# Reordered layer-0 cross-attention pipeline: instruction order of the vector and tensor engine loop bodies

A Trainium2 kernel in raw Bass, reviewed for correctness before it was run.

## The reference

~~~python
import numpy as np
import jax
import jax.numpy as jnp
def _softmax(x, axis=-1):
    return jax.nn.softmax(x, axis=axis)
def _gelu(x):
    return jax.nn.gelu(x, approximate=True)
def _silu(x):
    return jax.nn.silu(x)
def _sigmoid(x):
    return jax.nn.sigmoid(x)
def _layernorm(x, axis=-1, eps=1e-05):
    m = jnp.mean(x, axis=axis, keepdims=True)
    v = jnp.var(x, axis=axis, keepdims=True)
    return (x - m) / jnp.sqrt(v + eps)
def _scatter_add(tgt, idx, src, axis=0):
    return tgt.at[idx].add(src)
def _segment_sum(src, seg, n):
    return jax.ops.segment_sum(src, seg, n)
kernel_name = 'mk_xattn_ffn_d2_seqx_r8_2e4a65'
def setup_inputs(seed: int=0):
    np.random.seed(seed)
    _w = jnp.asarray
    def _rec_inputs():
        import jax
        import jax.numpy as jnp
        _rk = jax.random.key(seed)
        x = -0.000125 + 0.9999 * jax.random.normal(jax.random.fold_in(_rk, 1), (16, 128, 128), jnp.float32)
        _lenS = 128 - jax.random.randint(jax.random.fold_in(_rk, 7), (16,), 0, max(1, 128 // 4) + 1, jnp.int32)
        _lenS2 = 128 - jax.random.randint(jax.random.fold_in(_rk, 8), (16,), 0, max(1, 128 // 4) + 1, jnp.int32)
        _ctx_768P = jax.random.normal(jax.random.fold_in(_rk, 11), (16, 16, 96), jnp.float32)
        _ctx_768c = jax.random.dirichlet(jax.random.fold_in(_rk, 511), 0.3 * jnp.ones((16,), jnp.float32), (16, 128))
        _ctx_768t = jnp.einsum('bsk,bkd->bsd', _ctx_768c, _ctx_768P)
        _ctx_768t = _ctx_768t * jax.lax.rsqrt(jnp.mean(jnp.square(_ctx_768t)) + 1e-12) * 0.953939
        ctx_768 = 0.00272024 + 0.999456 * (_ctx_768t + 0.3 * jax.random.normal(jax.random.fold_in(_rk, 611), (16, 128, 96), jnp.float32))
        return (x, ctx_768)
    x, ctx_768 = _rec_inputs()
    def _L0_xattn_setup():
        import jax, jax.numpy as jnp
        import numpy as np
        N_HEADS = 16
        DIM_EMBED = 128
        DIM_CROSS = 96
        DIM_HEAD = DIM_EMBED // N_HEADS
        key = jax.random.key(seed)
        ks = jax.random.split(key, 10)
        B, Sq, Sk = (8, 512, 77)
        s_e = 1.0 / np.sqrt(DIM_EMBED)
        s_c = 1.0 / np.sqrt(DIM_CROSS)
        return {'x': jax.random.normal(ks[0], (B, Sq, DIM_EMBED), jnp.float32), 'y': jax.random.normal(ks[1], (B, Sk, DIM_CROSS), jnp.float32), 'wq': jax.random.normal(ks[2], (DIM_EMBED, DIM_EMBED), jnp.float32) * s_e, 'bq': jax.random.normal(ks[3], (DIM_EMBED,), jnp.float32) * 0.01, 'wk': jax.random.normal(ks[4], (DIM_CROSS, DIM_EMBED), jnp.float32) * s_c, 'bk': jax.random.normal(ks[5], (DIM_EMBED,), jnp.float32) * 0.01, 'wv': jax.random.normal(ks[6], (DIM_CROSS, DIM_EMBED), jnp.float32) * s_c, 'bv': jax.random.normal(ks[7], (DIM_EMBED,), jnp.float32) * 0.01, 'wo': jax.random.normal(ks[8], (DIM_EMBED, DIM_EMBED), jnp.float32) * s_e, 'bo': jax.random.normal(ks[9], (DIM_EMBED,), jnp.float32) * 0.01}
    _L0_xattn_all = _L0_xattn_setup()
    _L0_xattn_in = {k: v for k, v in _L0_xattn_all.items() if k in ('wq', 'bq', 'wk', 'bk', 'wv', 'bv', 'wo', 'bo')}
    del _L0_xattn_all
    def _L0_ffn_setup():
        import jax, jax.numpy as jnp
        import numpy as np
        key = jax.random.key(seed)
        k1, k2, k3 = jax.random.split(key, 3)
        B, T, D, E = (4, 256, 128, 8)
        x = jax.random.normal(k1, (B, T, D), dtype=jnp.float32)
        gate_w = jax.random.normal(k2, (E, D), dtype=jnp.float32) * (1.0 / np.sqrt(D))
        bound = float(np.sqrt(6.0 / (D + D)))
        We = jax.random.uniform(k3, (E, D, D), dtype=jnp.float32, minval=-bound, maxval=bound)
        return {'x': x, 'gate_w': gate_w, 'We': We}
    _L0_ffn_all = _L0_ffn_setup()
    _L0_ffn_in = {k: v for k, v in _L0_ffn_all.items() if k in ('gate_w', 'We')}
    del _L0_ffn_all
    def _L1_xattn_setup():
        import jax, jax.numpy as jnp
        import numpy as np
        HEADS = 16
        DIM_HEAD = 64
        RANK = 32
        LORA_W = 1.0
        IPA_SCALE = 1.0
        IPA_TOKENS = 4
        SCALE = DIM_HEAD ** (-0.5)
        def _split_heads(t):
            b, n, _ = t.shape
            return t.reshape(b, n, HEADS, DIM_HEAD).transpose(0, 2, 1, 3)
        def _merge_heads(t):
            b, h, n, d = t.shape
            return t.transpose(0, 2, 1, 3).reshape(b, n, h * d)
        def _attention(q_in, k_in, v_in):
            q = _split_heads(q_in)
            k = _split_heads(k_in)
            v = _split_heads(v_in)
            s = jnp.einsum('bhid,bhjd->bhij', q, k) * SCALE
            p = jax.nn.softmax(s, axis=-1)
            o = jnp.einsum('bhij,bhjd->bhid', p, v)
            return _merge_heads(o)
        def _lora(t, down, up, alpha):
            return t @ down @ up * (LORA_W * alpha[0] / RANK)
        key = jax.random.key(seed)
        ks = jax.random.split(key, 20)
        B, N, QD, CD, ID = (8, 512, 128, 96, HEADS * DIM_HEAD)
        CTX = 77 + IPA_TOKENS
        s = 0.02
        return {'x': jax.random.normal(ks[0], (B, N, QD), jnp.float32), 'context': jax.random.normal(ks[1], (B, CTX, CD), jnp.float32), 'Wq': jax.random.normal(ks[2], (QD, ID), jnp.float32) * s, 'Wk': jax.random.normal(ks[3], (CD, ID), jnp.float32) * s, 'Wv': jax.random.normal(ks[4], (CD, ID), jnp.float32) * s, 'Wo': jax.random.normal(ks[5], (ID, QD), jnp.float32) * s, 'bo': jnp.zeros((QD,), jnp.float32), 'q_down': jax.random.normal(ks[6], (QD, RANK), jnp.float32) * s, 'q_up': jax.random.normal(ks[7], (RANK, ID), jnp.float32) * s, 'q_alpha': jnp.ones((1,), jnp.float32) * RANK, 'k_down': jax.random.normal(ks[8], (CD, RANK), jnp.float32) * s, 'k_up': jax.random.normal(ks[9], (RANK, ID), jnp.float32) * s, 'k_alpha': jnp.ones((1,), jnp.float32) * RANK, 'v_down': jax.random.normal(ks[10], (CD, RANK), jnp.float32) * s, 'v_up': jax.random.normal(ks[11], (RANK, ID), jnp.float32) * s, 'v_alpha': jnp.ones((1,), jnp.float32) * RANK, 'o_down': jax.random.normal(ks[12], (ID, RANK), jnp.float32) * s, 'o_up': jax.random.normal(ks[13], (RANK, QD), jnp.float32) * s, 'o_alpha': jnp.ones((1,), jnp.float32) * RANK, 'Wk_ipa': jax.random.normal(ks[14], (CD, ID), jnp.float32) * s, 'Wv_ipa': jax.random.normal(ks[15], (CD, ID), jnp.float32) * s}
    _L1_xattn_all = _L1_xattn_setup()
    _L1_xattn_in = {k: v for k, v in _L1_xattn_all.items() if k in ('Wq', 'Wk', 'Wv', 'Wo', 'bo', 'q_down', 'q_up', 'q_alpha', 'k_down', 'k_up', 'k_alpha', 'v_down', 'v_up', 'v_alpha', 'o_down', 'o_up', 'o_alpha', 'Wk_ipa', 'Wv_ipa')}
    del _L1_xattn_all
    def _L1_ffn_setup():
        import jax, jax.numpy as jnp
        import numpy as np
        import math
        B, S, D = (4, 256, 128)
        E, DFF = (16, 256)
        CAP_FACTOR = 2.0
        ROUTER_HIDDEN = 128
        CAPACITY = int(math.ceil(S * CAP_FACTOR / E))
        key = jax.random.key(seed)
        ks = jax.random.split(key, 6)
        def uinit(k, shape, fan_in):
            bound = math.sqrt(3.0) * math.sqrt(1.0 / 3.0) / math.sqrt(fan_in)
            return jax.random.uniform(k, shape, jnp.float32, -bound, bound)
        return {'hidden_states': jax.random.normal(ks[0], (B, S, D), jnp.float32), 'router_w1': jax.random.normal(ks[1], (D, ROUTER_HIDDEN), jnp.float32) / math.sqrt(D), 'router_w2': jax.random.normal(ks[2], (ROUTER_HIDDEN, E), jnp.float32) / math.sqrt(ROUTER_HIDDEN), 'w1': uinit(ks[3], (E, D, DFF), D), 'w2': uinit(ks[4], (E, D, DFF), D), 'w3': uinit(ks[5], (E, DFF, D), DFF)}
    _L1_ffn_all = _L1_ffn_setup()
    _L1_ffn_in = {k: v for k, v in _L1_ffn_all.items() if k in ('router_w1', 'router_w2', 'w1', 'w2', 'w3')}
    del _L1_ffn_all
    return {'x': x, 'ctx_768': ctx_768, 'L0_xattn_wq': _L0_xattn_in['wq'], 'L0_xattn_bq': _L0_xattn_in['bq'], 'L0_xattn_wk': _L0_xattn_in['wk'], 'L0_xattn_bk': _L0_xattn_in['bk'], 'L0_xattn_wv': _L0_xattn_in['wv'], 'L0_xattn_bv': _L0_xattn_in['bv'], 'L0_xattn_wo': _L0_xattn_in['wo'], 'L0_xattn_bo': _L0_xattn_in['bo'], 'L0_ffn_gate_w': _L0_ffn_in['gate_w'], 'L0_ffn_We': _L0_ffn_in['We'], 'L1_xattn_Wq': _L1_xattn_in['Wq'], 'L1_xattn_Wk': _L1_xattn_in['Wk'], 'L1_xattn_Wv': _L1_xattn_in['Wv'], 'L1_xattn_Wo': _L1_xattn_in['Wo'], 'L1_xattn_bo': _L1_xattn_in['bo'], 'L1_xattn_q_down': _L1_xattn_in['q_down'], 'L1_xattn_q_up': _L1_xattn_in['q_up'], 'L1_xattn_q_alpha': _L1_xattn_in['q_alpha'], 'L1_xattn_k_down': _L1_xattn_in['k_down'], 'L1_xattn_k_up': _L1_xattn_in['k_up'], 'L1_xattn_k_alpha': _L1_xattn_in['k_alpha'], 'L1_xattn_v_down': _L1_xattn_in['v_down'], 'L1_xattn_v_up': _L1_xattn_in['v_up'], 'L1_xattn_v_alpha': _L1_xattn_in['v_alpha'], 'L1_xattn_o_down': _L1_xattn_in['o_down'], 'L1_xattn_o_up': _L1_xattn_in['o_up'], 'L1_xattn_o_alpha': _L1_xattn_in['o_alpha'], 'L1_xattn_Wk_ipa': _L1_xattn_in['Wk_ipa'], 'L1_xattn_Wv_ipa': _L1_xattn_in['Wv_ipa'], 'L1_ffn_router_w1': _L1_ffn_in['router_w1'], 'L1_ffn_router_w2': _L1_ffn_in['router_w2'], 'L1_ffn_w1': _L1_ffn_in['w1'], 'L1_ffn_w2': _L1_ffn_in['w2'], 'L1_ffn_w3': _L1_ffn_in['w3']}
def reference(x, ctx_768, L0_xattn_wq, L0_xattn_bq, L0_xattn_wk, L0_xattn_bk, L0_xattn_wv, L0_xattn_bv, L0_xattn_wo, L0_xattn_bo, L0_ffn_gate_w, L0_ffn_We, L1_xattn_Wq, L1_xattn_Wk, L1_xattn_Wv, L1_xattn_Wo, L1_xattn_bo, L1_xattn_q_down, L1_xattn_q_up, L1_xattn_q_alpha, L1_xattn_k_down, L1_xattn_k_up, L1_xattn_k_alpha, L1_xattn_v_down, L1_xattn_v_up, L1_xattn_v_alpha, L1_xattn_o_down, L1_xattn_o_up, L1_xattn_o_alpha, L1_xattn_Wk_ipa, L1_xattn_Wv_ipa, L1_ffn_router_w1, L1_ffn_router_w2, L1_ffn_w1, L1_ffn_w2, L1_ffn_w3):
    import jax
    import jax.numpy as jnp
    def _L0_xattn_ref(x, y, wq, bq, wk, bk, wv, bv, wo, bo):
        import jax, jax.numpy as jnp
        import numpy as np
        N_HEADS = 16
        DIM_EMBED = 128
        DIM_CROSS = 96
        DIM_HEAD = DIM_EMBED // N_HEADS
        B, Sq, E = x.shape
        H, D = (N_HEADS, DIM_HEAD)
        q = (x @ wq + bq).reshape(B, Sq, H, D).transpose(0, 2, 1, 3)
        k = (y @ wk + bk).reshape(B, -1, H, D).transpose(0, 2, 1, 3)
        v = (y @ wv + bv).reshape(B, -1, H, D).transpose(0, 2, 1, 3)
        scores = jnp.einsum('bhqd,bhkd->bhqk', q, k) / jnp.sqrt(jnp.asarray(D, x.dtype))
        attn = jax.nn.softmax(scores, axis=-1)
        out = jnp.einsum('bhqk,bhkd->bhqd', attn, v)
        out = out.transpose(0, 2, 1, 3).reshape(B, Sq, E)
        return out @ wo + bo
    def _L0_ffn_ref(x, gate_w, We):
        import jax, jax.numpy as jnp
        import numpy as np
        top_k = 2
        logits = jnp.einsum('btd,ed->bte', x, gate_w)
        top_val, top_idx = jax.lax.top_k(logits, top_k)
        top_w = jax.nn.softmax(top_val, axis=-1)
        y_all = jnp.einsum('btd,edm->btem', x, We)
        x_experts = jnp.take_along_axis(y_all, top_idx[..., None], axis=2)
        out = jnp.sum(x_experts * top_w[..., None], axis=2)
        return out
    def _L1_xattn_ref(x, context, Wq, Wk, Wv, Wo, bo, q_down, q_up, q_alpha, k_down, k_up, k_alpha, v_down, v_up, v_alpha, o_down, o_up, o_alpha, Wk_ipa, Wv_ipa):
        import jax, jax.numpy as jnp
        import numpy as np
        HEADS = 16
        DIM_HEAD = 64
        RANK = 32
        LORA_W = 1.0
        IPA_SCALE = 1.0
        IPA_TOKENS = 4
        SCALE = DIM_HEAD ** (-0.5)
        def _split_heads(t):
            b, n, _ = t.shape
            return t.reshape(b, n, HEADS, DIM_HEAD).transpose(0, 2, 1, 3)
        def _merge_heads(t):
            b, h, n, d = t.shape
            return t.transpose(0, 2, 1, 3).reshape(b, n, h * d)
        def _attention(q_in, k_in, v_in):
            q = _split_heads(q_in)
            k = _split_heads(k_in)
            v = _split_heads(v_in)
            s = jnp.einsum('bhid,bhjd->bhij', q, k) * SCALE
            p = jax.nn.softmax(s, axis=-1)
            o = jnp.einsum('bhij,bhjd->bhid', p, v)
            return _merge_heads(o)
        def _lora(t, down, up, alpha):
            return t @ down @ up * (LORA_W * alpha[0] / RANK)
        q_in = x @ Wq + _lora(x, q_down, q_up, q_alpha)
        end = context.shape[1] - IPA_TOKENS
        org_ctx = context[:, :end, :]
        ipa_ctx = context[:, end:, :]
        k_in = org_ctx @ Wk + _lora(org_ctx, k_down, k_up, k_alpha)
        v_in = org_ctx @ Wv + _lora(org_ctx, v_down, v_up, v_alpha)
        out = _attention(q_in, k_in, v_in)
        ipa_k = ipa_ctx @ Wk_ipa
        ipa_v = ipa_ctx @ Wv_ipa
        out_ipa = _attention(q_in, ipa_k, ipa_v)
        out = out + IPA_SCALE * out_ipa
        return out @ Wo + bo + _lora(out, o_down, o_up, o_alpha)
    def _L1_ffn_ref(hidden_states, router_w1, router_w2, w1, w2, w3):
        import jax, jax.numpy as jnp
        import numpy as np
        import math
        B, S, D = (4, 256, 128)
        E, DFF = (16, 256)
        CAP_FACTOR = 2.0
        ROUTER_HIDDEN = 128
        CAPACITY = int(math.ceil(S * CAP_FACTOR / E))
        b, s, d = hidden_states.shape
        e = w1.shape[0]
        cap = CAPACITY
        router_logits = jax.nn.silu(hidden_states @ router_w1) @ router_w2
        expert_probs = jax.nn.softmax(router_logits.transpose(0, 2, 1), axis=-1)
        expert_weights, token_indices = jax.lax.top_k(expert_probs, cap)
        expert_weights = expert_weights / (expert_weights.sum(-1, keepdims=True) + 1e-09)
        expert_inputs = jax.vmap(lambda h, i: h[i])(hidden_states, token_indices)
        gate = jax.nn.silu(jnp.einsum('becd,edf->becf', expert_inputs, w1))
        value = jnp.einsum('becd,edf->becf', expert_inputs, w2)
        expert_out = jnp.einsum('becf,efd->becd', gate * value, w3)
        weighted = expert_out * expert_weights[..., None]
        def combine(idx, vals):
            return jnp.zeros((s, d), vals.dtype).at[idx.reshape(-1)].add(vals.reshape(-1, d))
        output = jax.vmap(combine)(token_indices, weighted)
        return output
    x = x + _L0_xattn_ref(_layernorm(x, axis=-1), ctx_768, L0_xattn_wq, L0_xattn_bq, L0_xattn_wk, L0_xattn_bk, L0_xattn_wv, L0_xattn_bv, L0_xattn_wo, L0_xattn_bo)
    x = x + _L0_ffn_ref(_layernorm(x, axis=-1), L0_ffn_gate_w, L0_ffn_We)
    x = x + _L1_xattn_ref(_layernorm(x, axis=-1), ctx_768, L1_xattn_Wq, L1_xattn_Wk, L1_xattn_Wv, L1_xattn_Wo, L1_xattn_bo, L1_xattn_q_down, L1_xattn_q_up, L1_xattn_q_alpha, L1_xattn_k_down, L1_xattn_k_up, L1_xattn_k_alpha, L1_xattn_v_down, L1_xattn_v_up, L1_xattn_v_alpha, L1_xattn_o_down, L1_xattn_o_up, L1_xattn_o_alpha, L1_xattn_Wk_ipa, L1_xattn_Wv_ipa)
    x = x + _L1_ffn_ref(_layernorm(x, axis=-1), L1_ffn_router_w1, L1_ffn_router_w2, L1_ffn_w1, L1_ffn_w2, L1_ffn_w3)
    return x
_drawn_inputs = setup_inputs
def setup_inputs(seed=0):
    import zlib
    import numpy as np
    out = dict(_drawn_inputs(seed))
    spreads = {'L1_xattn_bo': (0.0, 0.1)}
    factors = {'L0_xattn_bq': 3.415,
     'L0_xattn_bk': 8.0,
     'L1_xattn_Wq': 8.0,
     'L1_xattn_Wk': 8.0,
     'L1_xattn_q_down': 8.0,
     'L1_xattn_q_up': 8.0,
     'L1_xattn_k_down': 8.0,
     'L1_xattn_k_up': 8.0,
     'L1_xattn_v_down': 8.0,
     'L1_xattn_v_up': 8.0,
     'L1_xattn_o_down': 6.69,
     'L1_xattn_o_up': 6.362,
     'L1_xattn_Wk_ipa': 8.0,
     'L1_ffn_router_w1': 8.0,
     'L1_ffn_router_w2': 8.0,
     'L1_ffn_w1': 8.0,
     'L1_ffn_w2': 8.0,
     'L1_ffn_w3': 8.0}
    for name, (base, spread) in spreads.items():
        noise = np.random.default_rng([zlib.crc32(name.encode()), seed]).standard_normal(out[name].shape)
        drawn = base * np.exp(spread * noise) if base else spread * noise
        out[name] = jnp.asarray(drawn.astype(out[name].dtype))
    for name, factor in factors.items():
        out[name] = (out[name] * factor).astype(out[name].dtype)
    return out
~~~

## The kernel before

This version passed the check below.

Parts that the change does not touch are left out, as marked.

~~~python
from contextlib import ExitStack
import concourse.bass as bass
from concourse import mybir
F32 = mybir.dt.float32
BF16 = mybir.dt.bfloat16
I32 = mybir.dt.int32
ALU = mybir.AluOpType
ACT = mybir.ActivationFunctionType
X = mybir.AxisListType.X
B, S, D = 16, 128, 128
C = 96
H = 16
D0 = D // H
D1 = 64
ID = H * D1
RANK = 32
IPA = 4
ORG = S - IPA
E0 = 8
E1, F1 = 16, 256
EG = E1 // 4
CAP = 32
EPS = 1e-5
CH = 4
NCH = H // CH
BANK = 512
# ... lines 27 to 45 left out
def build_program(nc, T, out):
    with ExitStack() as ctx:
        def sb(name, shape, dt=F32):
            return ctx.enter_context(nc.sbuf_tensor(name, shape, dt))
        def sem(name):
            return ctx.enter_context(nc.semaphore(name))
        banks = ctx.enter_context(nc.psum_tensor("bank", [128, 8, BANK], F32))
        bank = [banks[:, n, :] for n in range(8)]
        TURN0, OUT0 = bank[0], bank[1]
        MAX0, SC0 = banks[:, 2:4, :], banks[:, 4:8, :]
        MAXB = bank[0]
        SCB = bank[1:3]
        OB = bank[3:5]
        PB = bank[5:7]
        TB = bank[7]
# ... lines 61 to 66 left out
        minus_half = sb("minus_half", [128, B])
        x_all = sb("x_all", [128, B, D])
        ctx_all = sb("ctx_all", [128, B, C])
        stats = sb("stats", [128, B, 6])
# ... lines 71 to 116 left out
        rsum0 = sb("rsum0", [128, 2, 128])
        o0T = sb("o0T", [128, 2, 128])
        hmask = sb("hmask", [128, H])
        own_row = sb("own_row", [128, CH])
# ... lines 121 to 137 left out
        bias0 = early.take([128, D])
        wo0 = early.take([128, D])
        gate_in = sb("gate_in", [E0, D])
        gateT = early.take([D, E0])
# ... lines 142 to 215 left out
        ipa_v_dram = nc.dram_tensor("ipa_v_scratch", (B, 2 * IPA, 8, D), F32, kind="Internal").ap()
# ... lines 217 to 221 left out
        A = named(sem, "a", "ctx_tr cT xn xb tr xT qkv q_sb q_bf k_sb v_sb vm km qm smax maxed negT negT_sb "
                            "score exp pv rsum o proj x_new stats")
        F = named(sem, "f", "gate_tr gateT lower xn tr xT logit step ex slot y ys0 ys1 ysum x_new stats")
        W = named(sem, "w", "turned downT alpha zeros made taken out back")
        Z = named(sem, "z", "xn tr xT q q_sb k0 k1 k0_sb k1_sb v v_sb score maxed sub exp sum rsum norm turned p_sb o o_sb "
                            "proj x_new stats ipa_score ipa_step ipa_sub ipa_exp ipa_p ipa_turn ipa_pT")
        R = named(sem, "r", "wide count xn tr xT hid h logit step ex turned slot")
        G = named(sem, "g", "xn row turned oh got xg")
        X1 = named(sem, "x", "w0 w1 w2 w3 gv silu h eo eo_act eo_dve")
        w_in = (X1.w0, X1.w1, X1.w2, X1.w3)
        Y = named(sem, "y", "sum x_new stored")
# ... lines 233 to 235 left out
        FOLDS = 16
# ... lines 237 to 241 left out
        def dve_xn(dve, Z, b, u):
            dve.tensor_scalar(xn[:, u, :], x_all[:, b, :], mv[:, b, 0:1], rstd[:, b, :],
                              ALU.subtract, ALU.mult).then_inc(Z.xn, 1)
        def dve_residual(dve, Z, t, add):
            dve.tensor_tensor(x_all[:, t, :], add, x_all[:, t, :], ALU.add).then_inc(Z.x_new, 1)
            dve.wait_ge(Z.x_new, t + 1)
        def dve_stats(dve, Z, t):
            dve.bn_stats(stats[:, t, :], x_all[:, t, :]).then_inc(Z.stats, 1)
        def experts(eng, first, body):
            first(0, 0, 0)
# ... lines 252 to 263 left out
        def _(sp):
            def load(first, end, x_done, ctx_done):
                sp.dma_start(x_all[:, first:end, :], T["x"][first:end, :, :].rearrange("b s d -> s b d")).then_inc(x_done, 16)
                sp.dma_start(ctx_all[:, first:end, :], T["ctx_768"][first:end, :, :].rearrange("b s c -> s b c"))\
                    .then_inc(ctx_done, 16)
# ... lines 269 to 273 left out
            sp.dma_start(wv0[:, :], T["L0_xattn_wv"]).then_inc(got.attn0, 16)
            sp.dma_start(wo0[:, :], T["L0_xattn_wo"]).then_inc(got.attn0, 16)
            sp.dma_start(bias0[:, :], T["L0_xattn_bo"].rearrange("(a n) -> a n", a=1).broadcast_to((128, D))).then_inc(got.attn0, 16)
            load(4, B, got.x, got.ctx)
# ... lines 278 to 319 left out
            with sp.Fori(0, B) as b:
                sp.wait_ge(Y.x_new, b + 1)
                sp.dma_start(out[b, :, :], x_all[:, b, :]).then_inc(Y.stored, 16)
            sp.wait_ge(Y.stored, 16 * B)
        @block.gpsimd
        def _(pool):
# ... lines 326 to 354 left out
            def body(b):
# ... lines 356 to 358 left out
                if there(a):
                    pool.wait_ge(A.xn, a + 1)
                    pool.tensor_tensor(x_all[:, a, :], x_all[:, a, :], bias0[:, :], ALU.add).then_inc(A.xb, 1)
                if there(c):
                    pool.wait_ge(A.k_sb, c + 1)
# ... lines 364 to 366 left out
                    pool.wait_ge(A.q_sb, c + 1)
                    after(pool, A.score, 2 * (c - 3))
                    pool.tensor_tensor(qm0[:, c % 4, :, :], q0T[:, c % 2, :].unsqueeze(1).broadcast_to(wide0), own_rows,
                                       ALU.mult).then_inc(A.qm, 1)
                    pool.wait_ge(A.v_sb, c + 1)
                    after(pool, A.pv, c - 4)
                    pool.tensor_tensor(vm0[:, c % 5, :, :], v0T[:, c % 2, :].unsqueeze(1).broadcast_to(wide0), own_col[:, :, :],
                                       ALU.mult).then_inc(A.vm, 1)
            for b in range(-4, B):
                body(b)
            rstds(2, 0, B - 2)
            rstds(2, B - 2, B)
            engines_meet(pool, 1)
            pool.memset(ipa_kT, 0.0).then_inc(W.zeros, 1)
            pool.memset(ipa_vT, 0.0).then_inc(W.zeros, 1)
            pool.memset(lower[:, :, :], 1.0).then_inc(F.lower, 1)
            pool.wait_ge(F.lower, 1)
            pool.affine_select(out=lower[:, :, :], in_=lower[:, :, :], compare_op=ALU.is_ge, fill=0.0, base=-1,
                               pattern=[[1, E0], [-1, E0]], channel_multiplier=0).then_inc(F.lower, 1)
            pool.wait_ge(F.lower, 2)
            pool.wait_ge(W.made, FOLDS)
            rstds(3, 0, B - 2)
            rstds(3, B - 2, B)
            engines_meet(pool, 2)
            for b in range(B):
                for n in range(CH):
                    pool.wait_ge(Z.rsum, CH * b + n + 1)
                    part = p1[:, b % 2, n, :, :]
                    pool.tensor_tensor(part, part, rsum1[:, b % 2, CH * n:CH * n + CH].unsqueeze(2).broadcast_to((128, CH, ORG)),
                                       ALU.mult).then_inc(Z.norm, 1)
            pool.memset(rw2_wide[:, :], 0.0).then_inc(R.wide, 1)
            pool.iota(count_i[:, :], [[1, 128]], base=0, channel_multiplier=0).then_inc(R.count, 1)
            pool.wait_ge(R.count, 1)
            pool.tensor_copy(count[:, :], count_i[:, :]).then_inc(R.count, 1)
            pool.wait_ge(got.route, 32)
            pool.wait_ge(R.wide, 1)
            pool.tensor_copy(rw2_wide[:, :].rearrange("p (b n) -> p b n", b=8)[:, :, 0:E1],
                             rw2[:, :].unsqueeze(1).broadcast_to((D, 8, E1))).then_inc(R.wide, 1)
            rstds(4, 0, B - 2)
            rstds(4, B - 2, B)
            engines_meet(pool, 3)
            def body(b, u):
                pool.wait_ge(R.tr, 4)
                after(pool, G.got, b - 1)
                pool.tensor_copy(xn[:, u, :], xn_all[:, b, :]).then_inc(G.xn, 1)
            body(0, 0)
            body(1, 1)
            with pool.Fori(0, B // 2 - 1) as i:
                body(i * 2 + 2, 0)
                body(i * 2 + 3, 1)
            engines_meet(pool, 4)
            engines_meet(pool, 5)
        @block.vector
        def _(dve):
            dve.memset(ipa_pT[H * IPA:H * IPA + 1, :, :], 1.0).then_inc(made.ones, 1)
            def variances(stats_done, n, first, end):
                dve.wait_ge(stats_done, end)
                for b in range(first, end):
                    dve.bn_aggr(mv[:, b, :], stats[:, b, :]).then_inc(ln.mv, 1)
                dve.wait_ge(ln.mv, (n - 1) * B + end)
                dve.tensor_scalar(veps[:, first:end], mv[:, first:end, 1], EPS, None, ALU.add).then_inc(ln.veps, 1)
            def first_statistics(first, end, loaded):
                dve.wait_ge(loaded, 16)
                for b in range(first, end):
                    dve_stats(dve, ln, b)
                variances(ln.stats, 1, first, end)
            first_statistics(0, 4, got.x0)
            dve.wait_ge(made.hmask, 3)
            dve.tensor_reduce(own_row[:, :], hmask[:, :].rearrange("p (i g) -> p g i", g=CH), X, ALU.add)\
                .then_inc(made.masks, 1)
            dve.wait_ge(made.ident, 4)
            dve.tensor_reduce(first_row[:, :], ident[:, :].rearrange("p (i r) -> p r i", i=4)[:, 0:CH, :], X, ALU.add)\
                .then_inc(made.masks, 1)
            dve.wait_ge(made.masks, 2)
            dve.tensor_copy(pick0[:, :, :], first_row[:, :].unsqueeze(2).broadcast_to((128, CH, 128))).then_inc(made.masks, 1)
            def xn0_of(b):
                dve.tensor_scalar(xn_in[:, b % 3, :], x_all[:, b, :], mv[:, b, 0:1], rstd[:, b, :],
                                  ALU.subtract, ALU.mult).then_inc(A.xn, 1)
            dve.wait_ge(ln.rstd, 1)
            xn0_of(0)
            dve.wait_ge(got.attn0, 16 * 8)
            dve.tensor_copy(bv0_wide[:, :], bv0[:, :].broadcast_to((128, 128))).then_inc(made.bias_w, 1)
            dve.wait_ge(made.bias_p, 1)
            dve.tensor_tensor(bias0[:, :], OUT0[:, 0:D], bias0[:, :], ALU.add).then_inc(made.bias, 1)
            dve.wait_ge(made.consts, 2)
            def normalize(to, first, end, rstds_done, done):
                dve.wait_ge(ln.rstd, rstds_done)
                for b in range(first, end):
                    dve.tensor_scalar(to[:, b, :], x_all[:, b, :], mv[:, b, 0:1], rstd[:, b, :],
                                      ALU.subtract, ALU.mult).then_inc(done, 1)
            def maxima(m, pair):
                dve.wait_ge(A.smax, 2 * m + pair + 1)
                after(dve, A.negT, m - 1)
                to = negmax0[:, m % 2, :].rearrange("p (i r) -> p i r", i=4)[:, 2 * pair:2 * pair + 2, 0:CH]
                dve.tensor_reduce(to, MAX0.rearrange("p i (g n) -> p i g n", g=CH), X, ALU.max, negate=True)\
                    .then_inc(A.maxed, 1)
            def body(b):
                n, m, t, y = b + 1, b + 2, b - 1, b - 2
                if b == -3:
                    first_statistics(4, B, got.x)
                if there(y):
                    dve.wait_ge(A.proj, y + 1)
                if there(n):
                    dve.wait_ge(A.negT, n + 1)
                    dve.tensor_copy(negmax0T[:, n % 2, :], OUT0[:, 256:384]).then_inc(A.negT_sb, 1)
                if there(y):
                    dve.wait_ge(A.xb, y + 1)
                    dve_residual(dve, A, y, OUT0[:, 384:512])
                if there(m):
                    maxima(m, 0)
                if there(y):
                    dve_stats(dve, A, y)
                if b == -3:
                    dve.wait_ge(ln.rstd, 2)
                if there(b + 5):
                    xn0_of(b + 5)
                if there(m):
                    maxima(m, 1)
                if there(t):
                    dve.wait_ge(A.pv, t + 1)
                    dve.reciprocal(rsum0[:, t % 2, :], OUT0[:, 128:256]).then_inc(A.rsum, 1)
                    dve.wait_ge(A.rsum, t + 1)
                    dve.tensor_tensor(o0T[:, t % 2, :], OUT0[:, 0:128], rsum0[:, t % 2, :], ALU.mult).then_inc(A.o, 1)
            for b in range(-4, B + 2):
                if b == B:
                    variances(A.stats, 2, 0, B - 2)
                body(b)
            normalize(xn0, 0, B - 2, 3, F.xn)
            variances(A.stats, 2, B - 2, B)
            engines_meet(dve, 1)
            dve.wait_ge(F.gate_tr, 1)
            dve.tensor_copy(gateT[:, :], TB[:, 0:E0]).then_inc(F.gateT, 1)
            dve.wait_ge(F.lower, 2)
            normalize(xn0, B - 2, B, 4, F.xn)
            steps = 0
            def step(ins):
                nonlocal steps
                steps += 1
                ins.then_inc(F.step, 1)
                dve.wait_ge(F.step, steps)
            each, pairs = (128, B, E0), (128, B, E0, E0)
            dve.wait_ge(F.logit, 4)
            step(dve.tensor_copy(lg[:, :, :], PB[0][:, 0:B * E0].rearrange("p (b e) -> p b e", b=B)))
            step(dve.tensor_reduce(top0[:, :], lg[:, :, :], X, ALU.max))
            step(dve.tensor_tensor(ew[:, :, :], lg[:, :, :], top0[:, :].unsqueeze(2).broadcast_to(each), ALU.subtract))
            mine = lg[:, :, :].unsqueeze(3).broadcast_to(pairs)
            other = lg[:, :, :].unsqueeze(2).broadcast_to(pairs)
            step(dve.tensor_tensor(tie[:, :, :, :], other, mine, ALU.is_ge))
            step(dve.tensor_tensor(tie[:, :, :, :], tie[:, :, :, :], lower[:, :, :].unsqueeze(1).broadcast_to(pairs),
                                   ALU.mult))
            step(dve.tensor_tensor(beat[:, :, :, :], other, mine, ALU.is_gt))
            step(dve.tensor_tensor(beat[:, :, :, :], beat[:, :, :, :], tie[:, :, :, :], ALU.max))
            step(dve.tensor_reduce(nbeat[:, :, :], beat[:, :, :, :], X, ALU.add))
            dve.wait_ge(F.ex, 1)
            step(dve.scalar_tensor_tensor(ew[:, :, :], nbeat[:, :, :], 1.5, ew[:, :, :], ALU.is_lt, ALU.mult))
            step(dve.tensor_reduce(wsum[:, :], ew[:, :, :], X, ALU.add))
            step(dve.reciprocal(wsum[:, :], wsum[:, :]))
            step(dve.tensor_tensor(ffn_w[:, :, :], ew[:, :, :], wsum[:, :].unsqueeze(2).broadcast_to(each), ALU.mult))
            def body(b, u):
                t, half = b - 1, E0 // 2
                if there(b):
                    dve.wait_ge(F.y, b + 1)
                    dve.tensor_tensor(ys[:, u, half:E0, :], blocks((SCB, OB)[u][1]),
                                      ffn_w[:, b, half:E0].unsqueeze(2).broadcast_to((128, half, D)), ALU.mult)\
                        .then_inc(F.ys1, 1)
                if there(t):
                    dve.wait_ge(F.ysum, t + 1)
                    dve_residual(dve, F, t, ysum[:, 1 - u, :])
                if there(b):
                    dve.wait_ge(F.ys1, b + 1)
                    dve.wait_ge(F.ys0, 4 * b + 4)
                    dve.tensor_reduce(ysum[:, u, :], ys[:, u, :, :].rearrange("p e d -> p d e"), X, ALU.add)\
                        .then_inc(F.ysum, 1)
                if there(t):
                    dve_stats(dve, F, t)
            body(0, 0)
            body(1, 1)
            with dve.Fori(0, B // 2 - 2) as i:
                body(i * 2 + 2, 0)
                body(i * 2 + 3, 1)
            body(B - 2, 0)
            variances(F.stats, 3, 0, B - 2)
            body(B - 1, 1)
            body(B, 0)
            variances(F.stats, 3, B - 2, B)
            engines_meet(dve, 2)
            dve.wait_ge(ln.rstd, 6)
            def xn1_of(b):
                dve_xn(dve, Z, b, b % 2)
            def shifted(b, n):
                got_s = bank[n][:, 0:CH * ORG].rearrange("p (c n) -> p c n", c=CH)
                dve.wait_ge(Z.score, CH * b + n + 1)
                dve.tensor_reduce(negmax1[:, b % 2, CH * n:CH * n + CH], got_s, X, ALU.max, negate=True).then_inc(Z.maxed, 1)
            def turned(t, n):
                dve.wait_ge(Z.turned, CH * t + n + 1)
                dve.tensor_copy(p1T[:, CH * n:CH * n + CH, :], blocks(bank[(4, 6, 5, 4)[n]], ORG)).then_inc(Z.p_sb, 1)
            def summed(b, n):
                dve.wait_ge(Z.exp, CH * b + n + 1)
                part = slice(CH * n, CH * n + CH)
                dve.tensor_reduce(sums1[:, b % 2, part], p1[:, b % 2, n, :, :], X, ALU.add).then_inc(Z.sum, 1)
                dve.wait_ge(Z.sum, CH * b + n + 1)
                dve.reciprocal(rsum1[:, b % 2, part], sums1[:, b % 2, part]).then_inc(Z.rsum, 1)
            def ipa_scores(f):
                dve.wait_ge(Z.ipa_score, f + 1)
                sc = bank[7][:, 0:H * IPA].rearrange("p (h j) -> p h j", h=H)
                dve.tensor_reduce(ipa_max[:, f % 2, :], sc, X, ALU.max).then_inc(Z.ipa_step, 1)
                dve.wait_ge(Z.ipa_step, f * 3 + 1)
                dve.tensor_tensor(ipa_s[:, f % 2, :, :], sc, ipa_max[:, f % 2, :].unsqueeze(2).broadcast_to((128, H, IPA)),
                                  ALU.subtract).then_inc(Z.ipa_sub, 1)
            def ipa_norm(f):
                dve.wait_ge(Z.ipa_exp, f + 1)
                dve.tensor_reduce(ipa_sum[:, f % 2, :], ipa_s[:, f % 2, :, :], X, ALU.add).then_inc(Z.ipa_step, 1)
                dve.wait_ge(Z.ipa_step, f * 3 + 2)
                dve.reciprocal(ipa_sum[:, f % 2, :], ipa_sum[:, f % 2, :]).then_inc(Z.ipa_step, 1)
                dve.wait_ge(Z.ipa_step, f * 3 + 3)
                dve.tensor_tensor(ipa_s[:, f % 2, :, :], ipa_s[:, f % 2, :, :],
                                  ipa_sum[:, f % 2, :].unsqueeze(2).broadcast_to((128, H, IPA)), ALU.mult)\
                    .then_inc(Z.ipa_p, 1)
            def body(b):
# ... lines 586 to 619 left out
                if there(t):
                    dve.wait_ge(Z.proj, t + 1)
                    dve_residual(dve, Z, t, bank[7][:, 0:D])
                    dve_stats(dve, Z, t)
                if there(b + 3):
# ... lines 625 to 643 left out
            for t in range(2):
                dve.wait_ge(R.ex, t + 1)
                ready()
                dve.tensor_reduce(ex_sum[:, t, :], probs[:, t, :], X, ALU.add).then_inc(R.step, 1)
            for t in range(2):
                ready()
# ... lines 650 to 668 left out
            for t in range(2):
                ready()
                dve.tensor_reduce(ex_sum[:, t, :], top[:, t, :], X, ALU.add).then_inc(R.step, 1)
            for t in range(2):
                ready()
                dve.tensor_scalar(ex_sum[:, t, :], ex_sum[:, t, :], 1e-9, None, ALU.add).then_inc(R.step, 1)
            for t in range(2):
                ready()
# ... lines 677 to 717 left out
            with dve.Fori(0, B // 2) as i:
                for u in range(2):
                    b = i * 2 + u
                    dve.wait_ge(Y.sum, b + 1)
                    dve.tensor_tensor(x_all[:, b, :], bank[u][:, 0:D], x_all[:, b, :], ALU.add).then_inc(Y.x_new, 1)
        @block.scalar
        def _(act):
# ... lines 725 to 860 left out
            for n in range(4):
                act.wait_ge(R.tr, n + 1)
                act.activation(xT4[:, n, :, :], blocks(bank[n]), ACT.Copy).then_inc(R.xT, 1)
            for n in range(4):
                act.wait_ge(R.hid, n + 1)
                act.activation(hT4[:, n, :, :], blocks(bank[n]), ACT.Silu).then_inc(R.h, 1)
            act.preload_act_table(ACT.Exp)
            for t in range(2):
                act.wait_ge(R.step, t + 1)
                act.activation(probs[:, t, :], bank[4 + t][:, 0:128], ACT.Exp, bias=ex_max[:, t, :]).then_inc(R.ex, 1)
            def body(b, u):
                t = b - 1
                if there(b):
                    act.wait_ge(G.turned, b + 1)
                    after(act, G.got, b - 1)
                    act.activation(oh[:, u, 0:4, 0:128], blocks(bank[u]), ACT.Copy).then_inc(G.oh, 1)
                if there(t):
                    act.wait_ge(G.got, t + 1)
                    act.activation(xgT[:, t, :, :], bank[2 + (1 - u)][:, :].rearrange("p (e s) -> p e s", e=E1), ACT.Copy)\
                        .then_inc(G.xg, 1)
            body(0, 0)
            body(1, 1)
            with act.Fori(0, B // 2 - 1) as i:
                body(i * 2 + 2, 0)
                body(i * 2 + 3, 1)
            body(B, 0)
            act.preload_act_table(ACT.Silu)
            engines_meet(act, 4)
            def silus(e, g, q):
                for c in range(2):
                    act.wait_ge(X1.gv, 2 * e + c + 1)
                    after(act, X1.h, 2 * e + c - 1)
                    act.activation(sg[:, c, :], bank[2 * c][:, :], ACT.Silu).then_inc(X1.silu, 1)
            def body(e, g, q):
                if there_expert(e + 1):
                    silus(e + 1, g, q + 1)
                act.wait_ge(X1.eo, e + 1)
                for n in range(4):
                    ins = act.activation(eo_rows(g, q, 0, n), eo_got(q, 0, n), ACT.Copy)
                ins.then_inc(X1.eo_act, 1)
            act.drain().then_inc(X1.eo_act, 2)
            experts(act, silus, body)
            engines_meet(act, 5)
        @block.tensor
        def _(pe):
            pe.wait_ge(made.ident, 4)
            pe.wait_ge(made.ones, 1)
            def turn_ctx(n):
                pe.wait_ge(got.ctx0 if n == 0 else got.ctx, 16)
                for k in range(4):
                    mm = pe.transpose(blocks(SC0[:, n, :], C)[:, k, :], ctx_all[:, 4 * n + k, :], ident[:, :])
                mm.then_inc(A.ctx_tr, 1)
            def maxima(m, pair):
                pe.wait_ge(A.km, m + 1)
                pe.wait_ge(A.q_bf, m + 1)
                after(pe, A.maxed, 2 * m + pair - (1 - pair))
                for i in (2 * pair, 2 * pair + 1):
                    mm = pe.matmul(MAX0[:, i % 2, :], q0_bf[tile_rows(i), m % 3, :], km0[tile_rows(i), m % 3, :, :],
                                   start=True, stop=True)
                mm.then_inc(A.smax, 1)
            def scores(b):
                pe.wait_ge(A.negT_sb, b + 1)
                pe.wait_ge(A.qm, b + 1)
                pe.wait_ge(A.cT, 4)
                after(pe, A.exp, 2 * b)
                for g in range(CH):
                    for i in range(4):
                        pe.matmul(SC0[:, i, 128 * g:128 * g + 128], pick0[tile_rows(i), g, :], negmax0T[tile_rows(i), b % 2, :],
                                  start=(g == 0), stop=False)
                for i in range(4):
                    mm = pe.matmul(SC0[:, i, :], k0T[tile_rows(i), b % 4, :], qm0[tile_rows(i), b % 4, :, :],
                                   start=False, stop=True)
                    if i % 2 == 1:
                        mm.then_inc(A.score, 1)
            def values(t):
                pe.wait_ge(A.exp, 2 * t + 2)
                pe.wait_ge(A.vm, t + 1)
                after(pe, A.negT_sb, min(t + 3, B))
                after(pe, A.x_new, t)
                for part, of in ((0, vm0[:, t % 5, :, :]), (128, own_col)):
                    for g in range(CH):
                        for i in range(4):
                            mm = pe.matmul(OUT0[tile_rows(i), part:part + 128], of[:, g, tile_rows(i)],
                                           p0T[:, t % 2, i, g, :], start=(g == 0), stop=(g == CH - 1))
                mm.then_inc(A.pv, 1)
            def body(b):
                a, c, n, m, t, y = b + 4, b + 3, b + 1, b + 2, b - 1, b - 2
                if b + 4 < 4:
                    turn_ctx(b + 4)
                after(pe, A.xT, min(a, B))
                after(pe, A.v_sb, min(c, B))
                if there(a):
                    pe.wait_ge(A.xn, a + 1)
                    pe.transpose(TURN0[:, 0:128], xn_in[:, a % 3, :], ident[:, :]).then_inc(A.tr, 1)
                if there(c):
                    pe.wait_ge(A.xT, c + 1)
                    pe.wait_ge(A.cT, c // 4 + 1)
                    pe.matmul(TURN0[:, 256:384], wk0[:, :], cT_all[:, c, :], start=True, stop=True)
                    pe.matmul(TURN0[:, 128:256], wq0[:, :], xT[:, c % 2, :], start=True, stop=True)
                    pe.matmul(TURN0[:, 384:512], cT_all[:, c, :], wv0[:, :], start=True, stop=True).then_inc(A.qkv, 1)
                after(pe, A.o, min(y + 1, B))
                if there(n):
                    pe.wait_ge(A.maxed, 2 * n + 2)
                    pe.matmul(OUT0[:, 256:384], negmax0[:, n % 2, :], ident_bf[:, :], start=True, stop=True)\
                        .then_inc(A.negT, 1)
                if there(y):
                    pe.matmul(OUT0[:, 384:512], o0T[:, y % 2, :], wo0[:, :], start=True, stop=True).then_inc(A.proj, 1)
                if there(m):
                    maxima(m, 0)
                if there(b):
                    scores(b)
                if there(m):
                    maxima(m, 1)
                if there(t):
                    values(t)
            pe.wait_ge(got.attn0, 16 * 8)
            pe.wait_ge(made.bias_w, 1)
            pe.matmul(OUT0[:, 0:D], bv0_wide[:, :], wo0[:, :], start=True, stop=True).then_inc(made.bias_p, 1)
            pe.wait_ge(made.masks, 3)
            pe.wait_ge(made.bias, 1)
            for b in range(-4, B + 2):
                body(b)
            engines_meet(pe, 1)
            pe.wait_ge(got.ffn0, 32)
            pe.transpose(TB[:, 0:E0], gate_in[:, :], ident[0:E0, 0:E0]).then_inc(F.gate_tr, 1)
            def logits(n):
                pe.wait_ge(F.xT, n + 1)
                for b in range(4 * n, 4 * n + 4):
                    mm = pe.matmul(PB[0][:, E0 * b:E0 * b + E0], xT0[:, b, :], gateT[:, :], start=True, stop=True)
                mm.then_inc(F.logit, 1)
            for n in range(4):
                pe.wait_ge(F.xn, 4 * n + 4)
                if n == 3:
                    pe.wait_ge(F.gateT, 1)
                    logits(0)
                for k in range(4):
                    mm = pe.transpose(blocks(turn_bank[n])[:, k, :], xn0[:, 4 * n + k, :], ident[:, :])
                mm.then_inc(F.tr, 1)
            for n in range(1, 4):
                logits(n)
            pe.wait_ge(got.attn1, 16 * 19)
            for n, rows in enumerate((D, C, C)):
                mm = pe.matmul(PB[1][down_rows(n), 128 * n:128 * n + rows], down[0:rows, n, :], ident[0:rows, 0:rows],
                               start=True, stop=True)
            mm.then_inc(W.turned, 1)
            for n in range(2):
                for c in range(4):
                    mm = pe.transpose(blocks(SCB[n], RANK)[:, c, :], down_o[:, 4 * n + c, :], ident[:, :])
                mm.then_inc(W.turned, 1)
            def fold(s):
                to = fold_bank(s)
                if s >= 6:
                    pe.wait_ge(W.taken, s - 3)
                if s < 2:
                    for c in range(4):
                        part = slice(128 * (4 * s + c), 128 * (4 * s + c) + 128)
                        pe.matmul(blocks(to)[:, c, :], wq1[:, part], ident[:, :], start=True, stop=False)
                        mm = pe.matmul(blocks(to)[:, c, :], up_q[:, part], downT[:, 0, :], start=False, stop=True)
                elif s < 6:
                    w, n = (wk1, wv1)[s // 2 - 1], s % 2
                    mm = pe.matmul(to[0:C, :], ext[:, s // 2 - 1, :], w[:, 512 * n:512 * n + 512], start=True, stop=True)
                elif s < 8:
                    for c in range(4):
                        n = 4 * (s - 6) + c
                        pe.matmul(blocks(to)[:, c, :], ident[:, :], wo1[:, n, :], start=True, stop=False)
                        mm = pe.matmul(blocks(to)[:, c, :], downT[:, 1 + n, :], up_o[:, :], start=False, stop=True)
                elif s < 10:
                    part = slice(512 * (s - 8), 512 * (s - 8) + 512)
                    pe.matmul(to[:, :], ident[:, :], wq1[:, part], start=True, stop=False)
                    mm = pe.matmul(to[:, :], downT[:, 0, :], up_q[:, part], start=False, stop=True)
                elif s < 12:
                    for c in range(8):
                        mm = pe.matmul(to[:, 64 * c:64 * c + 64], (wki, wvi)[s - 10][:, 128 * c:128 * c + 128],
                                       cT_all[:, :, ORG:S], start=True, stop=True)
                elif s < 14:
                    pe.wait_ge(W.taken, 11)
                    for c in range(4):
                        n = 4 * (s - 12) + c
                        mm = pe.matmul(blocks(to)[:, c, :], wq1T[:, n, :], ipa_kT[:, n, :, :, :], start=True, stop=True)
                else:
                    pe.wait_ge(W.taken, 12)
                    for c in range(4):
                        n = 4 * (s - 14) + c
                        mm = pe.matmul(blocks(to)[:, c, :], ipa_vT[:, n, :, :, :], wo1[:, n, :], start=True, stop=True)
                mm.then_inc(W.made, 1)
            pe.wait_ge(F.xT, 4)
            pe.wait_ge(W.downT, 5)
            fold(0)
            fold(1)
            fold(2)
            fold(3)
            fold(4)
            pe.wait_ge(W.taken, 2)
            pe.wait_ge(F.step, 1)
            for b in range(B):
                if b >= 2:
                    pe.wait_ge(F.ys0, 4 * (b - 1))
                    pe.wait_ge(F.ys1, b - 1)
                for half in range(2):
                    mm = pe.matmul(blocks((SCB, OB)[b % 2][half]), xT0[:, b, :], we[:, 4 * half:4 * half + 4, :],
                                   start=True, stop=True)
                mm.then_inc(F.y, 1)
                if 5 + b < FOLDS:
                    fold(5 + b)
            engines_meet(pe, 2)
            def scores(b, half):
                pe.wait_ge(Z.q_sb, 2 * b + half + 1)
                pe.wait_ge((Z.k0_sb, Z.k1_sb)[half], b + 1)
                after(pe, Z.exp, CH * (b - 1) + 2 * half + 2)
                for c in range(CH):
                    for odd in range(2):
# ... lines 1072 to 1109 left out
            def body(b):
                f, t = b + 1, b - 1
                if there(b):
                    scores(b, 0)
                if there(t):
                    turn(t, 0, Z.o_sb, 2 * t)
                if there(f):
                    pe.wait_ge(Z.xT, f + 1)
                    after(pe, Z.x_new, b - 1)
                    pe.matmul(bank[7][:, 0:H * IPA], xT[:, f % 2, :], ipa_k[:, f, :], start=True, stop=True)\
                        .then_inc(Z.ipa_score, 1)
# ... lines 1121 to 1125 left out
                if there(b):
                    scores(b, 1)
                if there(t):
                    turn(t, 2, *((Z.q_sb, 2 * f + 1) if there(f) else (Z.v_sb, 2 * B - 1)))
# ... lines 1130 to 1149 left out
                if there(t):
                    pe.wait_ge(Z.o_sb, 2 * t + 2)
                    after(pe, Z.xT, min(b + 3, B))
                    after(pe, Z.ipa_pT, min(f + 1, B))
                    after(pe, Z.x_new, t)
                    for c in range(8):
                        pe.matmul(bank[7][:, 0:D], o1T[:, c, :], wo1[:, c, :], start=(c == 0), stop=False)
                    if t == 0:
                        pe.wait_ge(W.back, 16 * 8)
                    pe.matmul(bank[7][:, 0:D], ipa_pT[:, t % 3, :], ipa_v[:, t, :], start=False, stop=True).then_inc(Z.proj, 1)
            for b in range(-2, B + 1):
                body(b)
# ... lines 1162 to 1229 left out
            for b in range(B):
                after(pe, Y.x_new, b - 1)
                for g in range(EG):
                    mm = pe.matmul(bank[b % 2][:, 0:D], ohw[:, b, g, :], eo_all[:, b, g, :], start=(g == 0),
                                   stop=(g == EG - 1))
                mm.then_inc(Y.sum, 1)
def kernel(**inputs):
# ... lines 1237 to 1241 left out
    for name, value in inputs.items():
        a = _np.ascontiguousarray(value)
        arrays[f"in_{name}_dram"] = a
        tensors[name] = nc.dram_tensor(f"in_{name}_dram", a.shape, mybir.dt.from_np(a.dtype), kind="ExternalInput").ap()
    out = nc.dram_tensor("out_0_dram", (B, S, D), F32, kind="ExternalOutput").ap()
# ... lines 1247 to 1250 left out
~~~

## The change

The change reschedules the software pipeline of the first cross-attention. On the tensor engine, the first half of the score-maximum matmuls and the main score matmuls move ahead of the output projection and the transpose of the negated maxima, so that Exp can start sooner. On the vector engine, both maximum reductions move earlier, the residual add sits between the `negT` wait and the copy, and the wait on `A.x_new` moves down next to the statistics, so its latency is covered by other work. The arithmetic, the buffers and the semaphore totals stay as they were.

~~~diff
--- before.py
+++ after.py
@@ -463,26 +463,27 @@
             def body(b):
                 n, m, t, y = b + 1, b + 2, b - 1, b - 2
                 if b == -3:
                     first_statistics(4, B, got.x)
+                if there(m):
+                    maxima(m, 0)
+                if there(n):
+                    dve.wait_ge(A.negT, n + 1)
                 if there(y):
                     dve.wait_ge(A.proj, y + 1)
+                    dve.wait_ge(A.xb, y + 1)
+                    dve.tensor_tensor(x_all[:, y, :], OUT0[:, 384:512], x_all[:, y, :], ALU.add).then_inc(A.x_new, 1)
                 if there(n):
-                    dve.wait_ge(A.negT, n + 1)
                     dve.tensor_copy(negmax0T[:, n % 2, :], OUT0[:, 256:384]).then_inc(A.negT_sb, 1)
+                if there(m):
+                    maxima(m, 1)
                 if there(y):
-                    dve.wait_ge(A.xb, y + 1)
-                    dve_residual(dve, A, y, OUT0[:, 384:512])
-                if there(m):
-                    maxima(m, 0)
-                if there(y):
+                    dve.wait_ge(A.x_new, y + 1)
                     dve_stats(dve, A, y)
                 if b == -3:
                     dve.wait_ge(ln.rstd, 2)
                 if there(b + 5):
                     xn0_of(b + 5)
-                if there(m):
-                    maxima(m, 1)
                 if there(t):
                     dve.wait_ge(A.pv, t + 1)
                     dve.reciprocal(rsum0[:, t % 2, :], OUT0[:, 128:256]).then_inc(A.rsum, 1)
                     dve.wait_ge(A.rsum, t + 1)
@@ -957,19 +958,19 @@
                     pe.wait_ge(A.cT, c // 4 + 1)
                     pe.matmul(TURN0[:, 256:384], wk0[:, :], cT_all[:, c, :], start=True, stop=True)
                     pe.matmul(TURN0[:, 128:256], wq0[:, :], xT[:, c % 2, :], start=True, stop=True)
                     pe.matmul(TURN0[:, 384:512], cT_all[:, c, :], wv0[:, :], start=True, stop=True).then_inc(A.qkv, 1)
+                if there(m):
+                    maxima(m, 0)
+                if there(b):
+                    scores(b)
                 after(pe, A.o, min(y + 1, B))
+                if there(y):
+                    pe.matmul(OUT0[:, 384:512], o0T[:, y % 2, :], wo0[:, :], start=True, stop=True).then_inc(A.proj, 1)
                 if there(n):
                     pe.wait_ge(A.maxed, 2 * n + 2)
                     pe.matmul(OUT0[:, 256:384], negmax0[:, n % 2, :], ident_bf[:, :], start=True, stop=True)\
                         .then_inc(A.negT, 1)
-                if there(y):
-                    pe.matmul(OUT0[:, 384:512], o0T[:, y % 2, :], wo0[:, :], start=True, stop=True).then_inc(A.proj, 1)
-                if there(m):
-                    maxima(m, 0)
-                if there(b):
-                    scores(b)
                 if there(m):
                     maxima(m, 1)
                 if there(t):
                     values(t)
~~~

## The check

The check is the build for the chip, then a run in the instruction-level simulator with its race detector on. The run must end, and the outputs must be finite and agree with the reference within bounds. The ways it can end:

A. it passes
B. a data race: two accesses to the same memory (SBUF, PSUM or DRAM) that nothing orders, a PSUM bank conflict among them
C. a semaphore race: a wait that different increments can meet, or an increment or clear that is not ordered with a wait and can change what the wait sees
D. deadlock or hang: instructions wait on each other for ever, whether the build finds the cycle, the simulator stops, or the run times out
E. NaN or inf turns up in an output or on the way
F. wrong values: finite, but they differ from the reference by more than the check allows
G. a read of memory that was never written or still holds another tile's data, or an access out of bounds
H. the build refuses the kernel: no space, an operand or instruction that the hardware rules do not allow, or a check of the builder such as low-precision accumulation
I. the chip stops the program with an error

## The review, before the run

Indices in trip `b`: a=b+4, c=b+3, m=b+2, n=b+1, t=b-1, y=b-2. By its uses, `after(e, s, k)` waits for `s >= k`.

**MAX0 (banks 2 and 3), the riskiest place.** Both pairs write the same two banks through `MAX0[:, i % 2, :]`, and each vector reduction reads both. The count after reduction (m, pair) is 2m+pair+1. So `maxima(m, 0)` on the tensor engine may overwrite only after reduction (m-1, 1), when `maxed` is 2m.

Its own guard, `after(pe, A.maxed, 2 * m + pair - (1 - pair))`, gives 2m-1 for pair 0. That proves only reduction (m-1, 0). Pair 1 waits for 2m+1, which is right.

In the old order the missing count came from `pe.wait_ge(A.maxed, 2 * n + 2)`. With n = m-1 that is exactly 2m, and it stood before `maxima(m, 0)`. `after(pe, A.o, min(y + 1, B))` also stood before it. Both waits now come after.

Another chain covers most trips. The tensor engine waits `A.xn >= a + 1` = b+5 for its transpose. The vector engine makes that increment with `xn0_of(b + 5)` in its trip b-1, after `maxima(m, 1)` of that trip. This needs `there(a)`, so it holds only for b <= 11.

Trips 12 and 13 still run `maxima(14, 0)` and `maxima(15, 0)`, with no `A.xn` wait. Trip 12 in numbers:
- The guard is `maxed >= 27`, which is reduction (13, 0). Reduction (13, 1) makes 28.
- The last vector event known from `values(10)` in trip 11 is `negT_sb >= 13`. That copy now stands directly before reduction (13, 1).
- `A.xT` 16, `A.v_sb` 15, `A.km` 15 and `A.q_bf` 15 depend at most on `A.xn` 16, which comes from vector trip 10.
- `A.o >= 11` and `maxed >= 28` are waited for only after the writes.

So nothing visible orders the vector read of MAX0 before the tensor write. Part of the scalar and gpsimd code is not shown, but those stages have no evident reason to wait for `maxed`, `rsum` or `o`. The `values` matmuls and, in trip 12, the q/k/v matmuls give some time, but time is not an order. The Trainium skill's PSUM page says that a tensor write and a vector read in one bank and quadrant must be kept apart by semaphores.

**OUT0 (bank 1).** Safe.
- The projection waits for `A.o` b-1, the last vector read of the previous trip.
- In early trips without y, `negT` waits for `maxed` 2n+2, which follows the previous copy.
- The vector engine waits for `negT` n+1 before it reads the projection, so no `negT` write overlaps that read.
- `values(t)` waits for `negT_sb` min(t+3, B) and `x_new` t, covering both reads, the tail included.

**Other buffers.** Safe.
- `negmax0T[n % 2]`: its old reader `scores(n-2)` precedes `negT(n)`; `scores(b)` uses the other half.
- `negmax0[m % 2]`: `after(dve, A.negT, m - 1)` still stands.
- `xn_in`, three slots: `smax` of this trip proves the old transpose finished.
- `o0T`: the `proj` wait precedes the next write.
- SC0: `after(pe, A.exp, 2 * b)` and `A.cT` 4 remain.
- `qm0`, `km0` and `q0_bf` are only read earlier.

**Residual.** The add is inlined with the same increment, and `dve.wait_ge(A.x_new, y + 1)` still precedes `bn_stats`.

**Deadlock.** In trip b the tensor engine needs vector trip b-1 for `xn`, `negT_sb`, `o` and `maxed` 2n+2, the vector engine's first reduction of trip b for pair 1, and its residual add and copy of trip b for `values(t)`. From the tensor engine that reduction needs only `smax` 2m+1 and `negT` m-1, and the add and the copy need `proj` y+1 and `negT` n+1, all already issued. No cycle, at the ends either.

**Numerics, shapes, dtypes.** Unchanged.

Least trusted: `maxima(m, 0)` on the tensor engine in trips 12 and 13.

A 13%, B 80%, C 1%, D 1%, E 0.5%, F 3%, G 0.5%, H 0.5%, I 0.5%.
Forecast: B.

## The result

The version failed with a data race.

~~~text
PsumBankConflict: PSUM bank conflict (core 0): PE WRITE(bank) and the earlier DVE READ(bank) both use PSUM bank 2, partitions 0-31, and nothing orders them: the earlier instruction is DVE instruction #136 and engine PE is only synchronized with DVE instructions through #135. Two engines may not access one 2048-byte PSUM bank within the same 32-partition quadrant at the same time, reads included and whether or not their bytes overlap (here partitions 0-127 on DVE and 0-127 on PE): the bank is one single-ported RAM per partition and the hardware does not arbitrate. On trn2 the NEFF runs to completion and NRT reports TRAINIUM_NC_ERROR_TYPE_PSUM_COLLISION (NRT_EXEC_COMPLETED_WITH_ERR, code 1004), a colliding read can return corrupted data and a colliding Activation or DVE write is mostly dropped; measured for every pairing of a PE write, an Activation read or write and a DVE read or write in one block, clean across quadrants and across banks. Order the two with a semaphore wait, or put them on different banks. (neuron-cc's scheduler fences such pairs, in a pass concourse does not run; Tile serializes the accesses to each PSUM bank.)
Prior Instruction I-869 : DVE TensorReduce wait:S[a_negT]>=12 out=[dt.bfloat16@negmax0_set+192:[[256, 128], [32, 2], [1, 4]]] in=[dt.float32@bank_set+1024:[[4096, 128], [128, 8], [1, 128]]] op=AluOpType.max axis=AxisListType.X negate=True  update:S[a_maxed]++1
Current Instruction I-5033 :  PE Matmult wait:S[a_maxed]>=27 out=[dt.float32@bank_set+1024:[[4096, 128], [1, 512]]] in=[dt.bfloat16@early_set+18432:[[31744, 32], [1, 512]], dt.bfloat16@q0_bf_set+256:[[384, 32], [1, 128]]] start_tensor_calc=True stop_tensor_calc=True tile_size=(32, 128) tile_position=(0, 0) 
~~~

## The repair

A later version passed the same check. Against the failing version:

~~~diff
--- before.py
+++ after.py
@@ -908,19 +908,19 @@
             pe.wait_ge(made.ones, 1)
             def turn_ctx(n):
                 pe.wait_ge(got.ctx0 if n == 0 else got.ctx, 16)
                 for k in range(4):
                     mm = pe.transpose(blocks(SC0[:, n, :], C)[:, k, :], ctx_all[:, 4 * n + k, :], ident[:, :])
                 mm.then_inc(A.ctx_tr, 1)
             def maxima(m, pair):
                 pe.wait_ge(A.km, m + 1)
                 pe.wait_ge(A.q_bf, m + 1)
-                after(pe, A.maxed, 2 * m + pair - (1 - pair))
+                after(pe, A.maxed, 2 * m + pair)
                 for i in (2 * pair, 2 * pair + 1):
                     mm = pe.matmul(MAX0[:, i % 2, :], q0_bf[tile_rows(i), m % 3, :], km0[tile_rows(i), m % 3, :, :],
                                    start=True, stop=True)
                 mm.then_inc(A.smax, 1)
             def scores(b):
                 pe.wait_ge(A.negT_sb, b + 1)
                 pe.wait_ge(A.qm, b + 1)
                 pe.wait_ge(A.cT, 4)
                 after(pe, A.exp, 2 * b)
~~~

## Why

**The fault.** `maxima(m, pair)` on the tensor engine writes banks 2 and 3 for both pairs, through `MAX0[:, i % 2, :]`. The vector engine's `maxima` reads both banks each time and raises `A.maxed`. After its reduction (m, pair) the count is 2m + pair + 1. Before the tensor engine overwrites with (m, 0), reduction (m-1, 1) must be over, which means `maxed` is 2m.

The guard is `after(pe, A.maxed, 2 * m + pair - (1 - pair))`. For pair 1 it gives 2m + 1, which is right. For pair 0 it gives 2m - 1, one short: it proves only reduction (m-1, 0).

In the old order this did no harm. With n = m - 1, `pe.wait_ge(A.maxed, 2 * n + 2)` is exactly 2m, and it stood ahead of `maxima(m, 0)`. `after(pe, A.o, min(y + 1, B))` stood ahead too. The change puts `maxima(m, 0)` and `scores(b)` in front of both waits, so the short guard is left alone.

**Why it shows so late.** Up to trip 11 the tensor engine still waits `pe.wait_ge(A.xn, a + 1)`, count b + 5. The vector engine makes that increment in its trip b-1, where the line `xn0_of(b + 5)` handles tile b + 4. In the new vector order this stands after `maxima(m, 1)`, so reduction (m-1, 1) is covered by accident. In trip 12, a = 16 and the wait is gone.

**The message.**
- `wait:S[a_maxed]>=27` is 2m - 1 with m = 14 and pair 0, so b = 12. `tile_position=(0, 0)` and `bank_set+1024` are i = 0 in bank 2.
- The vector read waits `S[a_negT]>=12`, which is m - 1 for m = 13. Its output at `negmax0_set+192` is element 128 (odd m) plus 64 (pair 1). This is reduction (13, 1), whose increment makes 28.
- The tensor engine's latest vector event here is `negT_sb` 13, from `values(10)` in trip 11. That copy stands just before reduction (13, 1). Counted from the start of the vector block without the waits, that copy is instruction 135 and reduction (13, 1) is 136, which fits "only synchronized with DVE instructions through #135" against #136.

Trip 13 has the same gap by the same arithmetic: m = 15, guard 29, need 30. The run stopped earlier and does not show it.

**The repair.** Its one changed line, `after(pe, A.maxed, 2 * m + pair)`, raises pair 0 from 2m - 1 to 2m and leaves pair 1 at 2m + 1. For m = 14 the wait becomes 28, the increment of the very reduction that was racing. This is a cure: the write now waits for the read to complete, in every trip. It adds no cycle: in the code shown, the vector work up to reduction (m-1, 1) waits for no tensor work later than the trip before, and that version passed. No line of the repair is unrelated.

**Not settled.** Whether the two instructions would have overlapped in time is not shown. Restoring only the tensor order while keeping the new vector order should also remove the conflict, by the `2 * n + 2` wait; not run.

## On a chip

Yes, it can do harm on a chip: nothing keeps the matmul out of banks 2 and 3 while the vector reduction reads them, and the reduction could also pick up the next tile's scores. The PSUM page of the Trainium skill says that the hardware does not arbitrate such a pair, that the run ends with status 1004 and that colliding reads mostly return wrong data. No chip run is shown, so whether the two meet in time is open.

## The review in hindsight

The review was right in letter, place and trip. The deciding step was to derive the count that the overwrite needs and set it against the local guard: "That proves only reduction (m-1, 0)." It then found which wait had supplied the missing count, "With n = m-1 that is exactly 2m, and it stood before `maxima(m, 0)`", and saw that the move took it away.

The second step mattered as much. It did not stop at the accidental cover by `A.xn`, but asked where that wait ends: "This needs `there(a)`, so it holds only for b <= 11." Its figure for trip 12, "`maxed >= 27`, which is reduction (13, 0)", is the wait value in the tool's message.

One link rested on reasoning instead of lines: that the scalar and gpsimd stages "have no evident reason to wait for `maxed`". Part of those lines is left out above, it was marked as such, and the run bore it out.

## What to carry to other kernels

When instructions are reordered on one engine, list every wait that each moved instruction passes, and ask whether its own guard still gives the full count without them. Work that count out from the increments: a guard that is one short can stay hidden for as long as a stronger wait happens to stand in front. Check the last trips of a software pipeline separately, because a wait under a condition such as `there(a)` disappears there and takes its accidental ordering with it.
